# A change to a kernel

A Trainium2 kernel in Tile. Each change is traced through the code before it is run; then its result is given, and at the end why.

## The inputs

From the reference program:

~~~python
kernel_name = 'mk_decoder_postln_d4_seqx_r8_9a095b'
~~~

The reference program's inputs, by name, type and shape:

~~~text
x: float32 [16, 128, 128]
ctx_1024: float32 [16, 128, 128]
mask_BxSxS2_ik1: int32 [16, 128, 128]
mask_BxS2_if1: int32 [16, 128]
L0_attn_W_ih: float32 [80, 128]
L0_attn_W_hh: float32 [80, 20]
L0_attn_b_ih: float32 [80]
L0_attn_b_hh: float32 [80]
L0_attn_W_mu: float32 [3, 20]
L0_attn_b_mu: float32 [3]
L0_attn_W_sig: float32 [1, 20]
L0_attn_b_sig: float32 [1]
L0_xattn_Wq: float32 [128, 128]
L0_xattn_bq: float32 [128]
L0_xattn_Wk: float32 [128, 128]
L0_xattn_bk: float32 [128]
L0_xattn_Wv: float32 [128, 128]
L0_xattn_bv: float32 [128]
L0_xattn_Wo: float32 [128, 128]
L0_xattn_bo: float32 [128]
L0_ffn_g_info: float32 [12, 2, 128]
L0_ffn_W_qkv: float32 [128, 384]
L0_ffn_W_proj: float32 [128, 128]
L0_ffn_b_proj: float32 [128]
L1_attn_Wqkv: float32 [384, 128]
L1_attn_bqkv: float32 [384]
L1_attn_Wout: float32 [128, 128]
L1_attn_bout: float32 [128]
L1_attn_gamma: float32 [128]
L1_attn_beta: float32 [128]
L1_xattn_Wq: float32 [128, 128]
L1_xattn_bq: float32 [128]
L1_xattn_Wk: float32 [128, 128]
L1_xattn_bk: float32 [128]
L1_xattn_Wv: float32 [128, 128]
L1_xattn_bv: float32 [128]
L1_ffn_ln1_g: float32 [128]
L1_ffn_ln1_b: float32 [128]
L1_ffn_w1: float32 [512, 128]
L1_ffn_b1: float32 [512]
L1_ffn_ln2_g: float32 [512]
L1_ffn_ln2_b: float32 [512]
L1_ffn_w2: float32 [128, 512]
L1_ffn_b2: float32 [128]
L2_attn_q_w1: float32 [128, 512]
L2_attn_q_b1: float32 [512]
L2_attn_q_w2: float32 [512, 128]
L2_attn_q_b2: float32 [128]
L2_attn_k_w1: float32 [128, 512]
L2_attn_k_b1: float32 [512]
L2_attn_k_w2: float32 [512, 128]
L2_attn_k_b2: float32 [128]
L2_attn_v_w1: float32 [128, 512]
L2_attn_v_b1: float32 [512]
L2_attn_v_w2: float32 [512, 128]
L2_attn_v_b2: float32 [128]
L2_attn_proj_w: float32 [128, 128]
L2_attn_proj_b: float32 [128]
L2_xattn_Wq: float32 [128, 128]
L2_xattn_bq: float32 [128]
L2_xattn_Wk: float32 [128, 128]
L2_xattn_bk: float32 [128]
L2_xattn_Wv: float32 [128, 128]
L2_xattn_bv: float32 [128]
L2_xattn_Wo: float32 [128, 128]
L2_xattn_bo: float32 [128]
L2_ffn_ln1_g: float32 [128]
L2_ffn_ln1_b: float32 [128]
L2_ffn_w1: float32 [512, 128]
L2_ffn_b1: float32 [512]
L2_ffn_ln2_g: float32 [512]
L2_ffn_ln2_b: float32 [512]
L2_ffn_w2: float32 [128, 512]
L2_ffn_b2: float32 [128]
L3_attn_Wq: float32 [128, 128]
L3_attn_bq: float32 [128]
L3_attn_Wk: float32 [128, 8]
L3_attn_bk: float32 [8]
L3_attn_Wv: float32 [128, 8]
L3_attn_bv: float32 [8]
L3_attn_Wo: float32 [128, 128]
L3_attn_bo: float32 [128]
L3_xattn_ln_m_g: float32 [128]
L3_xattn_ln_m_b: float32 [128]
L3_xattn_ln_l_g: float32 [128]
L3_xattn_ln_l_b: float32 [128]
L3_xattn_Wq: float32 [128, 1024]
L3_xattn_Wkv: float32 [128, 2048]
L3_xattn_Wout: float32 [1024, 128]
L3_ffn_Wg: float32 [8, 128]
L3_ffn_W1: float32 [8, 512, 128]
L3_ffn_b1: float32 [8, 512]
L3_ffn_Wo: float32 [128, 256]
L3_ffn_bo: float32 [128]
~~~

## The kernel

This version passes the check below. Parts that the changes do not touch are left out, as marked.

~~~python
import numpy as _np
import concourse.bass as bass
import concourse.tile as tile
from concourse import mybir
from contextlib import ExitStack
F32 = mybir.dt.float32
F32R = mybir.dt.float32r
BF16 = mybir.dt.bfloat16
I32 = mybir.dt.int32
AF = mybir.ActivationFunctionType
ALU = mybir.AluOpType
AX = mybir.AxisListType
PSUM = bass.MemoryType.PSUM
DRAM = bass.MemoryType.DRAM
B, S, D, H, DK = 16, 128, 128, 16, 8
NG, GB = 4, 4
NT = GB * S
EPS = 1e-5
N2, N3, N4, N8 = 4, 2, 2, 2
NR, NV = 11, 4
NRING = {"M": 2, "E": 2}
SKEW = 3.0
SKEW2 = 6.0
BIG = 1e30
MAGIC = 12582912.0
NH1 = 18
_PERM = _np.array([(2 * hp + j) * DK + d for j in range(2) for d in range(DK) for hp in range(8)])
def _vpad(w):
    return _np.concatenate([w, _np.zeros((w.shape[0], 16), w.dtype)], axis=1)
def _blocks(w):
    k, n = w.shape
    return w.reshape(k // 128, 128, n).transpose(1, 0, 2).reshape(128, -1)
_ROT = _np.array([2, 3, 0, 1])
def layout(i):
    W = {}
    c = _np.ascontiguousarray
# ... lines 37 to 51 left out
    dk = _PERM % DK
    rot = _np.where(dk < 4, (_PERM - dk) + _ROT[dk % 4], _PERM)
    rk = _np.where(dk < 4, _ROT[dk % 4], dk)
    W["l3a"] = _np.concatenate([i["L3_attn_Wq"][:, _PERM], i["L3_attn_Wq"][:, rot],
                                i["L3_attn_Wk"][:, dk], i["L3_attn_Wk"][:, rk],
                                _vpad(_np.tile(i["L3_attn_Wv"], (1, H))), i["L3_attn_Wo"]], 1)
# ... lines 58 to 63 left out
    cols = [("l0x_bq", i["L0_xattn_bq"][_PERM]), ("l0x_bk", i["L0_xattn_bk"][_PERM]),
# ... lines 65 to 69 left out
            ("l2x_bq", i["L2_xattn_bq"][_PERM]), ("l2x_bk", i["L2_xattn_bk"][_PERM]), ("l2x_bv", i["L2_xattn_bv"]),
            ("l3a_bq", i["L3_attn_bq"][_PERM]), ("l3a_bqr", i["L3_attn_bq"][rot]),
            ("l3a_bk", i["L3_attn_bk"][dk]), ("l3a_bkr", i["L3_attn_bk"][rk]), ("l3a_bv", _np.tile(i["L3_attn_bv"], H)),
            ("l3x_gm", i["L3_xattn_ln_m_g"]), ("l3x_bm", i["L3_xattn_ln_m_b"]),
# ... lines 74 to 95 left out
    W = {k: c(v) for k, v in W.items()}
# ... lines 97 to 101 left out
    C = _np.ones((128, S), f)
    Sn = _np.zeros((128, S), f)
    for p in range(128):
        d = int(dk[p])
        if d < 4:
            C[p] = cos[:, d]
            Sn[p] = sin[:, d] * (-1 if d < 2 else 1)
    head = _np.zeros((128, 16), f)
    for p in range(128):
# ... lines 111 to 117 left out
    K = {"id": _np.eye(128, dtype=f),
# ... lines 119 to 130 left out
    W["k16"] = c(_np.tile(((t + 1) / f(128))[None], (16, 1)).astype(f))
# ... lines 132 to 142 left out
class Decoder:
    def __init__(self, ctx, tc, ap, meta):
        self.ctx, self.tc, self.nc, self.ap, self.meta = ctx, tc, tc.nc, ap, meta
        nc = self.nc
        P = lambda n, bufs=1, **k: ctx.enter_context(tc.tile_pool(name=n, bufs=bufs, **k))
        self.cp = P("const")
        self.xp = P("x", 6)
        self.wk = P("work", 2)
        self.sm = P("small", 4)
        self.dp = P("dram", 2, space=DRAM)
        self.ps = P("ps", 8, space=PSUM)
        self.rr = 0
        self.set = 0
        self.done = {}
        self.held = {}
        self.nvp = 0
        self.rot = 0
        cp = self.cp
        kt = cp.tile([128, ap["konst"].shape[1]], F32, name="kt")
        nc.sync.dma_start(kt, ap["konst"])
        self.k = {n: kt[:, o:o + w] for n, (o, w) in meta["konst"].items()}
        self.ident = self.k["id"]
        self.identb = cp.tile([128, 128], BF16, name="identb")
        nc.vector.tensor_copy(self.identb, self.ident)
        self.half = cp.tile([128, 16], F32, name="half")
        nc.vector.memset(self.half, -0.5)
        self.onesf = cp.tile([128, 128], F32, name="onesf")
        nc.vector.memset(self.onesf, 1.0)
        self.onesb = cp.tile([1, 128], BF16, name="onesb")
        nc.vector.memset(self.onesb, 1.0)
        self.cols = cp.tile([128, ap["cols"].shape[1]], F32, name="cols")
# ... lines 174 to 176 left out
        dram = lambda n, sh, dt=BF16: self.dp.tile(sh, dt, name=n, bufs=1)
# ... lines 178 to 187 left out
        self.vp = [cp.tile([128, NH1, 32], F32, name=f"vp{n}") for n in range(NV)]
        for n in range(NV):
            nc.gpsimd.memset(self.vp[n], 0.0)
            for h in range(NH1):
                w = 3 if h == 15 else 1
                nc.gpsimd.memset(self.vp[n][:, h, 24 + h % 3:24 + h % 3 + w], 1.0)
    def T2(self, shape, name, dt=F32):
        return self.wk.tile(shape, dt, name=name, tag=f"T2_{self.set}", bufs=N2)
    def T3(self, shape, name, dt=F32):
        return self.wk.tile(shape, dt, name=name, tag=f"T3_{self.set}", bufs=N3)
    def T4(self, shape, name, dt=F32):
        return self.wk.tile(shape, dt, name=name, tag=f"T4_{self.set}", bufs=N4)
    def T8(self, shape, name, dt=F32):
        return self.wk.tile(shape, dt, name=name, tag=f"T8_{self.set}", bufs=N8)
    def S(self, shape, name, dt=F32, bufs=1):
        return self.sm.tile(shape, dt, name=name, tag=f"{name}_{self.set}", bufs=bufs)
    def bank(self, name="bk", dt=F32, which=None):
        if which is None:
            which, h = "o", self.held.get(self.set)
            if h:
                self.rot += 1
                which = (h * NRING[h] + "o")[self.rot % (NRING[h] + 1)]
        tag, n = (f"own{self.set}", 1) if which == "o" else ("ring" + which, NRING[which])
        return self.ps.tile([128, 512 if dt == F32 else 1024], dt, name=name, tag=tag, bufs=n)
    def acquire(self, which="ME"):
        assert self.set not in self.held
        while True:
            for w in which:
                if w not in self.held.values():
                    self.held[self.set] = w
                    return w
            yield 0.5
    def release(self):
        del self.held[self.set]
    def row(self, n):
        if n not in self._rows:
            o, w = self.meta["rows"][n]
            t = self.cp.tile([128, w], F32, name="r_" + n, tag="R1", bufs=NR)
            self.nc.sync.dma_start(t, self.ap["rows"][:, o:o + w].to_broadcast([128, w]))
            self._rows[n] = t
        return self._rows[n]
    def wide_row(self, n):
        o, w = self.meta["rows"][n]
        t = self.T2([128, w], "r_" + n)
        self.nc.sync.dma_start(t, self.ap["rows"][:, o:o + w].to_broadcast([128, w]))
        return t
    def col(self, n, p=128):
        c = self.meta["cols"][n]
        return self.cols[:p, c:c + 1]
    def scaled_col(self, n, s):
        if n not in self.scol:
            t = self.cp.tile([128, 1], F32, name="sc_" + n)
            self.nc.vector.tensor_scalar(t, self.col(n), s, None, ALU.mult)
            self.scol[n] = t
        return self.scol[n]
    def load(self, src, shape, name, T, dt=F32):
        t = T(shape, name, F32 if dt == F32R else dt)
        self.nc.sync.dma_start(t, src)
        return t.bitcast(F32R) if dt == F32R else t
    def wait(self, n):
        while n not in self.done:
            yield 0.25
        return self.done[n]
    def evac(self, out, in_, eng=None):
        if eng is None:
            self.rr += 1
            eng = "sv"[self.rr % 2]
        if eng == "s":
            self.nc.scalar.copy(out, in_)
        else:
            self.nc.vector.tensor_copy(out, in_)
    def pmul(self, out, in_, s):
        self.nc.gpsimd.tensor_scalar(out, in_, s, 0.0, ALU.mult, ALU.add)
    def psub(self, out, a, b):
        self.nc.gpsimd.tensor_tensor(out, a, b, ALU.subtract)
    def padd(self, out, a, b):
        self.nc.gpsimd.tensor_tensor(out, a, b, ALU.add)
    def transpose4(self, x, eng=None, out=None, dt=F32):
        nc = self.nc
        pt = self.bank("ptr", dt)
        for b in range(GB):
            nc.tensor.transpose(pt[:, b * S:(b + 1) * S], x[:, b, :], self.ident if dt == F32 else self.identb)
        if out is None:
            out = self.T2([128, NT], "xT", dt)
        self.evac(out, pt[:, :NT], eng)
        return out
    def bias_x(self, x, row):
        xb = self.xp.tile([128, GB, D], F32, name="xb", tag=f"xb{self.set}", bufs=1)
        r = self.row(row) if isinstance(row, str) else row
        self.padd(xb, x, r.unsqueeze(1).to_broadcast([128, GB, D]))
        return xb
# ... lines 279 to 292 left out
    def norm(self, out, z, nm, rs, n=GB):
        for b in range(n):
            self.nc.gpsimd.tensor_scalar(out[:, b, :], z[:, b, :], nm[:, b:b + 1], rs[:, b:b + 1], ALU.add, ALU.mult)
    def post_ln(self, z):
        x = self.xp.tile([128, GB, D], F32, name="x", tag=f"x{self.set}", bufs=1)
        self.norm(x, z, *self.stats(z))
        return x
    def resid(self, ps, xb):
        z = self.T2([128, GB, D], "z")
        self.nc.vector.tensor_tensor(z, ps, xb, ALU.add)
        return self.post_ln(z)
    def split3(self, f, ps=None, bias=None, scale=None):
# ... lines 305 to 310 left out
        elif bias is not None:
            nc.scalar.activation(P3[:, 0, :], ps, AF.Identity, bias=bias)
            nc.vector.scalar_tensor_tensor(r, ps, bias, P3[:, 0, :], ALU.add, ALU.subtract)
        else:
            nc.scalar.activation(P3[:, 0, :], ps, AF.Copy, scale=scale)
            nc.vector.scalar_tensor_tensor(r, ps, scale, P3[:, 0, :], ALU.mult, ALU.subtract)
        self.pmul(P3[:, 1, :], r, 1.0)
        self.psub(P3[:, 2, :], r, P3[:, 1, :])
        return P3
    def to_dram(self, P3, which, Dt):
        nc = self.nc
        if which == "q":
            for lo, n, o in ((0, 3, 0), (0, 2, 3), (0, 1, 5)):
                nc.sync.dma_start(Dt[o:o + n].rearrange("s p t -> p s t"), P3[:, lo:lo + n, :])
        else:
            for part, n, o in ((0, 3, 0), (1, 2, 3), (2, 1, 5)):
                nc.sync.dma_start(Dt[o:o + n].rearrange("s p t -> p s t"),
                                  P3[:, part:part + 1, :].to_broadcast([128, n, NT]))
    def from_dram(self, Dt):
        st = self.T8([128, 8, NT], "stk", BF16)
        for j in range(2):
            self.nc.sync.dma_start(st[64 * j:64 * j + 64].rearrange("p h t -> p (h t)"),
                                   Dt.rearrange("s (j d hp) t -> j s d (hp t)", j=2, d=DK)[j])
        return st
    def row_max(self, qs, ks, K=48, add=None):
        nc = self.nc
        mx = self.S([128, GB, 2, 8], "mx")
        yield from self.acquire("M")
        for b in range(GB):
            t = slice(b * S, b * S + S)
# ... lines 341 to 352 left out
            yield 2.5
        self.release()
        mc = self.S([128, GB, 2, 2, 8], "mc", BF16)
        nc.vector.tensor_copy(mc[:, :, :, 0, :], mx)
        nc.vector.tensor_tensor(mc[:, :, :, 1, :], mx, mc[:, :, :, 0, :], ALU.subtract)
        pt = self.bank("ptm", BF16)
# ... lines 359 to 362 left out
        Dm = self.dp.tile([32, NT], BF16, name="Dm", tag=f"Dm{self.set}", bufs=1)
# ... lines 364 to 368 left out
    def exp_half(self, b, i, qs, ks, add=None, post=None):
        nc = self.nc
        t = slice(b * S, b * S + S)
        pT = self.T4([128, 8, S], "pT")
        pv = pT.rearrange("p (h j) q -> p h j q", j=2)
        for j in range(2):
            ps = self.bank("pss", which="E")
            if add is not None:
                nc.tensor.matmul(ps, self.identb, add[b].unsqueeze(1).to_broadcast([128, 4, S]), start=True, stop=True)
            for u in range(4):
                hp = 4 * i + u
                nc.tensor.matmul(ps[:, u * S:(u + 1) * S], ks[64 * j:64 * j + 64, hp, t], qs[64 * j:64 * j + 64, hp, t],
                                 start=add is None, stop=True, skip_group_check=True)
            o = pv[:, :, j, :]
            a = ps.rearrange("p (h q) -> p h q", h=4)
            if post is None:
                nc.scalar.activation(o, a, AF.Exp)
            else:
                post(o, a, j)
        return pT
    def v_into(self):
        self.nvp = (self.nvp + 1) % NV
        vp = self.vp[self.nvp]
        return vp, bass.AP(vp.tensor, vp.offset, [vp.ap[0], [96, 6], [40, 3], [1, 8]])
    def v_proj(self, xT, w, bias=None):
        nc = self.nc
        vs = self.T3([128, GB, 144], "vs")
        for b0 in (0, 2):
            pv = self.bank("pv")
            for bb in range(2):
                b = b0 + bb
                nc.tensor.matmul(pv[:, bb * 144:bb * 144 + 144], xT[:, b * S:(b + 1) * S], w, start=True, stop=True)
            o = vs[:, b0:b0 + 2, :]
            a = pv[:, :288].rearrange("p (b c) -> p b c", b=2)
            if bias is None:
                self.evac(o, a)
            else:
                nc.vector.tensor_tensor(o, a, bias.unsqueeze(1).to_broadcast([128, 2, 144]), ALU.add)
        return vs
    def v_copy(self, vs, b):
        vp, o = self.v_into()
        self.pmul(o, vs[:, b, :].rearrange("p (t i d) -> p t i d", i=3, d=8), 1.0)
        return vp
    def weighted(self, i, pT, vp, po, bb):
        nc = self.nc
        for h in ((0, 3, 6, 1, 4, 7, 2, 5), (8, 9, 12, 15, 10, 13, 11, 14))[i]:
            T = 6 * bb + h // 3
            r, c = 32 * (T % 4), T // 4 * S
            nc.tensor.matmul(po[r:r + 32, c:c + S], vp[:, h, :], pT[:, h - 8 * i, :],
                             start=(T < 4 and h % 3 == 0), stop=(h % 3 == 2 or h == 15), skip_group_check=True)
    def normalise(self, oT, at, b0, den_eps=None):
# ... lines 420 to 425 left out
        if den_eps is not None:
            nc.vector.tensor_scalar(rd, q4[:, :, 24:27], den_eps, None, ALU.add)
            nc.vector.reciprocal(rd, rd)
        else:
            nc.vector.reciprocal(rd, q4[:, :, 24:27])
        nc.vector.tensor_tensor(at[:, b0:b0 + 2, :].rearrange("p b (t i d) -> p (b t) i d", i=3, d=8),
                                q4[:, :, 0:24].rearrange("p t (i d) -> p t i d", d=8),
                                rd.unsqueeze(3).to_broadcast([128, 12, 3, 8]), ALU.mult)
    def out_proj(self, at, n, o, atT=None):
        wo = self.load(self.ap[n][:, o:o + 128], [128, D], "wo", self.T2)
        if atT is None:
            atT = self.transpose4(at[:, :, :128])
        ps = self.bank("pout")
        for b in range(GB):
            self.nc.tensor.matmul(ps[:, b * D:(b + 1) * D], atT[:, b * S:(b + 1) * S], wo, start=True, stop=True)
        return ps.rearrange("p (b d) -> p b d", b=GB)
    def attend(self, qs, ks, vs, add=None, post=None, den_eps=None):
        at = self.T3([128, GB, 144], "at")
        yield from self.acquire("E")
        prev, outs = None, []
        for b in range(GB + 1):
            for i in range(2):
# ... lines 448 to 454 left out
                if prev:
                    pb, pi, pT, pvp = prev
                    if pi == 0 and pb % 2 == 0:
                        po = self.bank("po", which="o")
                    self.weighted(pi, pT, pvp, po, pb % 2)
                    if pi == 1 and pb % 2 == 1:
                        oT = self.T2([128, 384], "oT")
                        self.evac(oT, po[:, :384], "s")
                        outs.append(oT)
                prev = new
                yield 1.2
        self.release()
        for n, oT in enumerate(outs):
            self.normalise(oT, at, 2 * n, den_eps)
        return at
    def proj(self, w, xT):
        ps = self.bank("ppr")
        self.nc.tensor.matmul(ps, w, xT, start=True, stop=True)
        return ps
    def fold_bias(self, wo, bv, row):
        nc = self.nc
        pb = self.bank("pb")
        nc.tensor.matmul(pb[:, :D], bv.to_broadcast([128, 128]), wo, start=True, stop=True)
        r = self.cp.tile([128, D], F32, name="fb_" + row)
        o, w = self.meta["rows"][row]
        nc.sync.dma_start(r, self.ap["rows"][:, o:o + w].to_broadcast([128, w]))
        nc.vector.tensor_tensor(r, pb[:, :D], r, ALU.add)
        self.done["bo_" + row[:3]] = r
    def prep_ctx(self, g, layers):
# ... lines 484 to 506 left out
    def prep(self, layers):
# ... lines 508 to 545 left out
        if 11 in layers:
            for e in range(8):
                yield from self.prep_hl("l3f1", e * 512, 512, f"l3f{e}")
            self.iota8 = self.cp.tile([128, 8], F32, name="iota8")
            for e in range(8):
                nc.vector.memset(self.iota8[:, e:e + 1], 8.0 - e)
            self.hb = self.cp.tile([128, 16], F32, name="hb")
# ... lines 553 to 555 left out
            self.wo3 = self.cp.tile([128, 264], F32, name="wo3")
            nc.sync.dma_start(self.wo3, self.ap["l3fo"])
            self.done["l3f"] = True
        if 9 in layers:
            r8 = DK ** -0.5
            self.cm = self.cp.tile([128, S], BF16, name="cm")
            self.cmT = self.cp.tile([128, S], BF16, name="cmT")
            nc.vector.tensor_scalar(self.cm, self.k["tril"], 1.0, BIG, ALU.subtract, ALU.mult)
            nc.vector.tensor_scalar(self.cmT, self.k["triu"], 1.0, BIG, ALU.subtract, ALU.mult)
            self.cs8 = self.cp.tile([128, 2, S], F32, name="cs8")
# ... lines 566 to 570 left out
    def hilo(self, w, hl):
        nc = self.nc
        nc.scalar.copy(hl[:, 0, :], w)
        self.psub(hl[:, 1, :], w, hl[:, 0, :].bitcast(F32))
    def prep_hl(self, n, o, w, key):
        t = self.load(self.ap[n][:, o:o + w], [128, w], "wst", self.T2)
        hl = self.T4([128, 2, w], "whl", F32R)
        self.hilo(t, hl)
        Dw = self.dram("D" + key, [128, 2, w], F32)
        self.nc.sync.dma_start(Dw, hl.bitcast(F32))
        self.done[key] = Dw
        yield
    def ternary(self, n, dt1, dt2):
        nc = self.nc
        for m, dt in ((0, dt1), (1, dt2)):
# ... lines 586 to 588 left out
            al = self.cp.tile([128, 1], F32, name=f"tqs_{n}{m}")
            pa = self.bank("pa")
            nc.tensor.matmul(pa[:, 0:1], self.onesf, a, start=True, stop=True)
            nc.vector.tensor_scalar(al, pa[:, 0:1], 1.0 / (128 * 512), 1e-5, ALU.mult, ALU.max)
            r = self.S([128, 1], "tqr")
            nc.vector.reciprocal(r, al)
# ... lines 595 to 598 left out
            nc.vector.tensor_scalar(o, t, -1.0, None, ALU.max)
            mem = F32 if dt == F32R else dt
            Dt = self.dram(f"Dt{n}{m}", [128, 512], mem)
            nc.sync.dma_start(Dt, o if mem == dt else o.bitcast(F32))
            self.done[f"{n}{m}"] = Dt, al
            yield
    def ln_T(self, y, gn, bn, hi, lo):
        nc = self.nc
        pt = self.bank("ptr")
        for b in range(GB):
            nc.tensor.transpose(pt[:, b * S:(b + 1) * S], y[:, b, :], self.ident)
        yT = self.T2([128, NT], "yT")
        nc.scalar.activation(yT, pt, AF.Identity, bias=self.col(bn), scale=self.col(gn))
        nc.vector.tensor_copy(hi, yT)
        self.psub(lo, yT, hi.bitcast(F32))
    def lstm(self, x):
        nc = self.nc
        E = 20
        xTs = []
        for g in range(NG):
            self.set = g
            xTs.append(self.transpose4(x[g]))
        lp = self.ctx.enter_context(self.tc.tile_pool(name="lstm", bufs=1))
        wih = self.T2([128, 80], "wih")
        nc.sync.dma_start(wih, self.ap["l0a"])
        whh = lp.tile([22, 80], F32, name="whh")
        nc.sync.dma_start(whh, self.ap["hh"])
        wmu = lp.tile([21, 4], F32, name="wmu")
        nc.sync.dma_start(wmu, self.ap["mu"])
        order = (1, 0, 2, 3)
        wx = lp.tile([128, 4, E], F32, name="wx")
        wh = lp.tile([22, 4, E], F32, name="wh")
        for n, g in enumerate(order):
            s = 1.0 if g == 2 else 0.5
            nc.vector.tensor_scalar(wx[:, n, :], wih[:, g * E:(g + 1) * E], s, None, ALU.mult)
            nc.vector.tensor_scalar(wh[:, n, :], whh[:, g * E:(g + 1) * E], s, None, ALU.mult)
# ... lines 635 to 637 left out
        h0 = lp.tile([22, B], F32, name="h0")
# ... lines 639 to 641 left out
        U = [lp.tile([E, 5, B], F32, name=f"U{n}") for n in range(2)]
        nc.vector.memset(U[0], 0.0)
        TB = 8
        for t0 in range(0, S, TB):
            with self.tc.high_priority():
                pg = self.bank("pg", which="E")
                p4 = pg.rearrange("p (t g b) -> p t g b", g=4, b=B)
                for n in range(4):
# ... lines 650 to 653 left out
                for tt in range(TB):
# ... lines 655 to 660 left out
                    ab = lp.tile([E, 2, B], F32, name="ab", tag="ab", bufs=2)
                    nc.vector.scalar_tensor_tensor(ab, u[:, 0:2, :], 1.0, u[:, 2:4, :], ALU.add, ALU.mult)
                    nc.vector.scalar_tensor_tensor(v[:, 2, :], ab[:, 0, :], 0.5, ab[:, 1, :], ALU.mult, ALU.add)
                    th = lp.tile([E, B], F32, name="th", tag="th", bufs=2)
# ... lines 665 to 674 left out
        sg = lp.tile([128, B], F32, name="sg")
# ... lines 676 to 680 left out
        pt = self.bank("ptw")
# ... lines 682 to 691 left out
        pt = self.bank("ptw")
        nc.tensor.transpose(pt[:, :B], mu, self.ident[:16, :16])
        nmu = lp.tile([128, B], F32, name="nmu")
# ... lines 695 to 722 left out
    def mha_x(self, x, g, li, pre, masks=False):
# ... lines 724 to 728 left out
        W = self.load(self.ap[pre][:, :400], [128, 400], "w_" + pre, self.T3)
# ... lines 730 to 737 left out
        yield from self.wait(f"k{li}_{g}")
        qs, ks = self.from_dram(self.Dq[g]), self.from_dram((self.Dk if li == 1 else self.Dk7)[g])
        yield 20
        yield from self.row_max(qs, ks, add=add)
        at = yield from self.attend(qs, ks, vs, add=addT)
# ... lines 743 to 745 left out
    def l0_masks(self, g):
        nc = self.nc
        mi = self.load(self.ap["mask_BxSxS2_ik1"][g * GB:(g + 1) * GB].rearrange("b q k -> q b k"), [128, GB, S], "mi", self.T2, I32)
        mm = self.T2([128, 2, NT], "mm", BF16)
        mn, mT = mm[:, 0].rearrange("p (b k) -> p b k", b=GB), mm[:, 1]
        nc.vector.tensor_scalar(mn, mi, 0.0, -1e10, ALU.is_equal, ALU.mult)
        self.transpose4(mn, dt=BF16, out=mT)
        return [mn[:, b, :] for b in range(GB)], [mT[:, b * S:(b + 1) * S] for b in range(GB)]
    def l0_qg(self):
        nc = self.nc
        self.k80 = self.cp.tile([80, 136], F32, name="k80")
        nc.sync.dma_start(self.k80, self.ap["k80"])
        qg = self.cp.tile([128, 2, DK, 8], F32, name="qg")
# ... lines 759 to 768 left out
        self.sim = self.cp.tile([128, B], F32, name="sim")
        self.nsim = 0
        self.qg = qg
    def l0_sim(self):
        nc, sim = self.nc, self.sim
        nc.vector.tensor_scalar(sim, sim, 1.0 / H, None, ALU.mult)
        pt = self.bank("pts")
# ... lines 776 to 780 left out
        pt = self.bank("pts")
# ... lines 782 to 792 left out
        pr = self.cp.tile([128, NG, 4, GB], F32, name="pr")
# ... lines 794 to 802 left out
    def l0_ffn(self, x, g):
# ... lines 804 to 807 left out
        k80, qg, sim = self.k80, self.qg, self.sim
        yield from self.acquire()
        W = self.load(self.ap["l0f"][:, :400], [128, 400], "w_l0f", self.T3)
        xT = self.transpose4(x)
        ps = self.proj(W[:, 0:128], xT)
# ... lines 813 to 816 left out
        self.to_dram(self.split3(None, ps, scale=r8), "q", self.Dq[g])
# ... lines 818 to 841 left out
        vs = self.v_proj(xT, W[:, 256:400])
        self.release()
        self.nsim += 1
        if self.nsim == NG:
# ... lines 846 to 849 left out
        pt = self.bank("ptp")
        nc.tensor.transpose(pt[:16, :S], pr[:, g].rearrange("p r b -> p (r b)"), self.ident)
        pb = self.S([16, S], "pb", BF16)
        nc.vector.tensor_copy(pb, pt[:16, :S])
        Dp = self.dp.tile([4, NT], BF16, name="Dp", tag=f"Dp{self.set}", bufs=1)
        nc.sync.dma_start(Dp.rearrange("r (b t) -> (r b) t", b=GB), pb)
        qs, ks = self.from_dram(self.Dq[g]), self.from_dram(self.Dk[g])
        for j in range(2):
# ... lines 858 to 890 left out
        yield from self.row_max(qs, ks, K=50)
        at = yield from self.attend(qs, ks, vs)
# ... lines 893 to 898 left out
    def l1_attn(self, x, g):
        nc = self.nc
        r8 = DK ** -0.5
        W = self.load(self.ap["l1a"][:, :400], [128, 400], "w_l1a", self.T3)
# ... lines 903 to 920 left out
        def post(o, p, j):
            if j == 0:
                nc.vector.tensor_tensor(o, p, tri.unsqueeze(1).to_broadcast([128, 4, S]), ALU.mult)
            else:
                nc.scalar.copy(o, p)
                nc.gpsimd.affine_select(o, o, [[0, 4], [1, S]], ALU.is_ge, 0.0, 0, -1)
        at = yield from self.attend(qs, ks, vs, post=post, den_eps=1e-4)
        ps = self.out_proj(at, "l1a", 400)
# ... lines 929 to 936 left out
    def l1_xattn(self, x, g):
        nc = self.nc
        W = self.load(self.ap["l1x"], [128, 384], "w_l1x", self.T3)
# ... lines 940 to 942 left out
        nc.scalar.activation(k, self.proj(W[:, 128:256], cT), AF.Identity, bias=self.col("l1x_bk"))
        pv = self.bank("pv1")
        for b in range(GB):
            nc.tensor.matmul(pv[:, b * S:(b + 1) * S], cT[:, b * S:(b + 1) * S], W[:, 256:384], start=True, stop=True)
        v = self.T2([128, GB, D], "v1")
        self.evac(v.rearrange("p b d -> p (b d)"), pv)
        mi = self.load(self.ap["mask_BxS2_if1"][g * GB:(g + 1) * GB].rearrange("b s -> (b s)").unsqueeze(0), [1, NT], "mi1", self.T2, I32)
        mrow = self.T3([1, NT], "mrow", BF16)
# ... lines 951 to 955 left out
        nc.vector.tensor_scalar(q, self.proj(W[:, 0:128], xT), self.col("l1x_bq"), D ** -0.5, ALU.add, ALU.mult)
        pS = self.bank("ps1")
        nc.tensor.matmul(pS, self.onesb, mrow, start=True, stop=False, skip_group_check=True)
        for b in range(GB):
            t = slice(b * S, b * S + S)
            nc.tensor.matmul(pS[:, t], q[:, t], k[:, t], start=False, stop=True, skip_group_check=True)
        mx = self.S([128, GB], "mx1")
        nc.vector.tensor_reduce(mx, pS.rearrange("p (b k) -> p b k", b=GB), AX.X, ALU.max, negate=True)
        p = self.T2([128, GB, S], "p1")
        s = self.S([128, GB], "s1")
        for b in range(GB):
            nc.scalar.activation(p[:, b, :], pS[:, b * S:(b + 1) * S], AF.Exp, bias=mx[:, b:b + 1], accum_out=s[:, b:b + 1])
        nc.vector.reciprocal(s, s)
        yield 6
        pT = self.transpose4(p)
        po = self.bank("po1")
        z = self.T2([128, GB, D], "z")
        for b in range(GB):
            t = slice(b * S, b * S + S)
            nc.tensor.matmul(po[:, t], pT[:, t], v[:, b, :], start=True, stop=True)
            nc.vector.scalar_tensor_tensor(z[:, b, :], po[:, t], s[:, b:b + 1], xb[:, b, :], ALU.mult, ALU.add)
        x = self.post_ln(z)
        yield 12
        return x
    def l1_ffn(self, x, g):
# ... lines 981 to 992 left out
        h = self.T8([128, GB, 512], "h")
        yield from self.acquire()
        for b in range(GB):
            t = slice(b * S, b * S + S)
# ... lines 997 to 1000 left out
            nc.scalar.activation(h[:, b, :], h[:, b, :], AF.Gelu)
        self.release()
        yield 6
        self.norm(h, h, *self.stats(h))
        yield 6
        t2 = self.load(D2, [128, 512], "t2", self.T2)
        hT = self.T8([128, 4, NT], "hT")
        yield from self.acquire()
        for k in range(4):
            pt = self.bank("pth")
# ... lines 1011 to 1013 left out
            if k % 2:
                yield 3
        po = self.bank("pof", which="o")
        self.release()
        for b in range(GB):
            for k in range(4):
                nc.tensor.matmul(po[:, b * D:(b + 1) * D], hT[:, k, b * S:(b + 1) * S], t2[:, 128 * k:128 * k + 128],
                                 start=k == 0, stop=k == 3)
        z = self.T2([128, GB, D], "z")
        nc.vector.scalar_tensor_tensor(z.rearrange("p b d -> p (b d)"), po, a2, xb.rearrange("p b d -> p (b d)"), ALU.mult, ALU.add)
        x = self.post_ln(z)
        yield 12
        return x
    def mm3(self, ps, wh, wl, xh, xl, first=True, last=True):
        nc = self.nc
        nc.tensor.matmul(ps, wh, xh, start=first, stop=False)
        nc.tensor.matmul(ps, wh, xl, start=False, stop=False)
        nc.tensor.matmul(ps, wl, xh, start=False, stop=last)
    def xT_hilo(self, x):
        nc = self.nc
        pt = self.bank("ptr")
        for b in range(GB):
            nc.tensor.transpose(pt[:, b * S:(b + 1) * S], x[:, b, :], self.ident)
        hi = self.T2([128, NT], "hi", F32R)
        lo = self.T2([128, NT], "lo", F32R)
        nc.scalar.copy(hi, pt)
        nc.vector.tensor_tensor(lo, pt, hi.bitcast(F32), ALU.subtract)
        return hi, lo
    def l2_attn(self, x, g):
# ... lines 1043 to 1046 left out
        vs = None
        lk = yield from self.acquire()
        for n, nm in enumerate("qkv"):
            Dw = yield from self.wait(f"l2a{n}")
# ... lines 1051 to 1056 left out
            for k in range(4):
                ph = self.bank("ph", which=lk)
                self.mm3(ph, w1[:, 0, k * 128:k * 128 + 128], w1[:, 1, k * 128:k * 128 + 128], xh, xl)
                nc.scalar.activation(h[:, k, :], ph, AF.Gelu, bias=self.col(f"l2a_{nm}1{k}"))
                if k % 2:
                    yield 3
            if nm == "v":
                vs = self.T3([128, GB, 144], "vs")
                for b0 in (0, 2):
                    pv = self.bank("pv2")
                    for bb in range(2):
                        b = b0 + bb
                        for k in range(4):
                            nc.tensor.matmul(pv[:, bb * 144:bb * 144 + 144], h[:, k, b * S:(b + 1) * S], w2[:, k * 144:k * 144 + 144], start=k == 0, stop=k == 3)
                    self.evac(vs[:, b0:b0 + 2, :].rearrange("p b c -> p (b c)"), pv[:, :288])
                    yield 2
            else:
                pp = self.bank("pp", which="o")
                for k in range(4):
                    nc.tensor.matmul(pp, w2[:, k * 128:k * 128 + 128], h[:, k, :], start=k == 0, stop=k == 3)
                bias = self.scaled_col("l2a_q2", r8) if nm == "q" else self.col("l2a_k2")
                self.to_dram(self.split3(None, pp, bias), nm, (self.Dq, self.Dk)[n][g])
                yield 4
        self.release()
        qs, ks = self.from_dram(self.Dq[g]), self.from_dram(self.Dk[g])
        yield 10
        yield from self.row_max(qs, ks)
        at = yield from self.attend(qs, ks, vs)
# ... lines 1085 to 1100 left out
    def l2_ffn(self, x, g):
# ... lines 1102 to 1117 left out
        h = self.T8([128, GB, 512], "h")
        yield from self.acquire()
        for b in range(GB):
            ph = self.bank("ph")
            nc.tensor.matmul(ph, qT[:, b * S:(b + 1) * S], t1, start=True, stop=True)
            nc.vector.scalar_tensor_tensor(h[:, b, :], ph, s1[:, b:b + 1], c1, ALU.mult, ALU.add)
            nc.scalar.activation(h[:, b, :], h[:, b, :], AF.Gelu)
        self.release()
        yield 6
        self.norm(h, h, *self.stats(h))
# ... lines 1128 to 1136 left out
        qT = self.T4([128, 4, NT], "qT4", BF16)
        yield from self.acquire()
        for k in range(4):
            self.transpose4(q[:, :, 128 * k:128 * k + 128], out=qT[:, k, :], dt=BF16)
        po = self.bank("pof", which="o")
        self.release()
        z = self.T2([128, GB, D], "z")
        for b in range(GB):
            for k in range(4):
                nc.tensor.matmul(po[:, b * D:(b + 1) * D], qT[:, k, b * S:(b + 1) * S], t2[:, 128 * k:128 * k + 128],
                                 start=k == 0, stop=k == 3)
            nc.vector.scalar_tensor_tensor(z[:, b, :], po[:, b * D:(b + 1) * D], m[:, b:b + 1], xb[:, b, :], ALU.mult, ALU.add)
        x = self.post_ln(z)
        yield 12
        return x
    def l3_attn(self, x, g):
        nc = self.nc
        yield from self.wait("l3a")
        W = self.load(self.ap["l3a"][:, :656], [128, 656], "w_l3a", self.T3)
# ... lines 1156 to 1164 left out
            nc.vector.scalar_tensor_tensor(v4(f), v4(p0), self.col(b0), cs(c), ALU.add, ALU.mult)
            nc.vector.scalar_tensor_tensor(v4(e), v4(p1), self.col(b1), cs(s), ALU.add, ALU.mult)
            self.padd(f, f, e)
            self.to_dram(self.split3(f), "qk"[n], (self.Dq, self.Dk)[n][g])
            yield 6
        vs = self.v_proj(xT, W[:, 512:656])
        qs, ks = self.from_dram(self.Dq[g]), self.from_dram(self.Dk[g])
        yield 12
        yield from self.row_max(qs, ks, add=[self.cm] * GB)
        at = yield from self.attend(qs, ks, vs, add=[self.cmT] * GB)
        x = self.resid(self.out_proj(at, "l3a", 656), xb)
        yield 12
        return x
    def l3_xattn(self, x, g):
        nc = self.nc
        Dh = yield from self.wait(f"ch{g}")
        khl = self.T8([128, 2, GB, 2, S], "khl", F32R)
        for e in range(2):
            nc.sync.dma_start(khl[:, e, :, 0, :].bitcast(F32), Dh[:, e].rearrange("p (b t) -> p b t", b=GB))
        kh, kl = khl[:, 0], khl[:, 1]
        y = self.T2([128, GB, D], "y")
        self.norm(y, x, *self.stats(x))
        pt = self.bank("ptr")
        for b in range(GB):
            nc.tensor.transpose(pt[:, b * S:(b + 1) * S], y[:, b, :], self.ident)
        yT = self.T2([128, NT], "yT")
        nc.scalar.activation(yT, pt, AF.Identity, bias=self.col("l3x_bl"), scale=self.col("l3x_gl"))
        yv = yT.rearrange("p (b t) -> p b t", b=GB)
        nc.vector.tensor_copy(kh[:, :, 1, :], yv)
        self.psub(kl[:, :, 1, :], yv, kh[:, :, 1, :].bitcast(F32))
        yield 10
        Dm = yield from self.wait("mh")
        z = self.T2([128, GB, D], "z")
        for ho in range(2):
            oT = self.T8([128, 4, NT], "oT3")
            for hq in range(2):
                n = 2 * ho + hq
                Dv = yield from self.wait(f"l3v{n}")
                wv = self.load(Dv, [128, 2, 256], "wv3", self.T3, F32R)
                for b0 in (0, 2):
                    lk = yield from self.acquire()
                    vs = self.T4([128, 2, 2, 256], "v3")
                    for bb in range(2):
                        pv = self.bank("pv3", which=lk)
                        b = b0 + bb
                        for c2 in range(2):
                            o = pv[:, c2 * 256:c2 * 256 + 256]
                            nc.tensor.matmul(o, kh[:, b, c2, :], wv[:, 0, :], start=True, stop=False)
                            nc.tensor.matmul(o, kl[:, b, c2, :], wv[:, 0, :], start=False, stop=False)
                            nc.tensor.matmul(o, kh[:, b, c2, :], wv[:, 1, :], start=False, stop=True)
                        self.evac(vs[:, bb].rearrange("p c n -> p (c n)"), pv)
                    yield 2.5
                    po = self.bank("po3", which="o")
                    for hp in range(2):
                        m = self.load(Dm[2 * n + hp], [128, 2, 2, 128], "m3", self.T3, F32R)
                        tt = self.T4([128, 2, 2, 256], "t3", F32R)
                        pt = self.bank("pt3", which=lk)
                        for u in range(2):
                            self.mm3(pt[:, u * 256:u * 256 + 256], m[:, 0, u, :], m[:, 1, u, :], kh[:, b0:b0 + 2, 1, :], kl[:, b0:b0 + 2, 1, :])
                        nc.scalar.copy(tt[:, 0].rearrange("p u t -> p (u t)"), pt)
                        nc.vector.tensor_tensor(tt[:, 1].rearrange("p u t -> p (u t)"), pt, tt[:, 0].rearrange("p u t -> p (u t)").bitcast(F32), ALU.subtract)
                        for bb in range(2):
                            b = b0 + bb
                            t = slice(bb * S, bb * S + S)
                            wc = slice((2 * hp + bb) * S, (2 * hp + bb) * S + S)
                            kf = kh[:, b].rearrange("p c t -> p (c t)")
                            klf = kl[:, b].rearrange("p c t -> p (c t)")
                            pS = self.bank("pS3", which=lk)
                            for u in range(2):
                                o = pS[:, u * 256:(u + 1) * 256]
                                nc.tensor.matmul(o, tt[:, 0, u, t], kf, start=True, stop=False)
                                nc.tensor.matmul(o, tt[:, 1, u, t], kf, start=False, stop=False)
                                nc.tensor.matmul(o, tt[:, 0, u, t], klf, start=False, stop=True)
                            mx = self.S([128, 2], "mx3", bufs=3)
                            nc.vector.tensor_reduce(mx, pS.rearrange("p (h k) -> p h k", h=2), AX.X, ALU.max, negate=True)
                            p = self.T2([128, 2, 256], "p3")
                            s = self.S([128, 2], "s3", bufs=3)
                            for u in range(2):
                                nc.scalar.activation(p[:, u, :], pS[:, u * 256:(u + 1) * 256], AF.Exp, bias=mx[:, u:u + 1], accum_out=s[:, u:u + 1])
                            nc.vector.reciprocal(s, s)
                            for u in range(2):
                                self.pmul(p[:, u, :], p[:, u, :], s[:, u:u + 1])
                            pt = self.bank("ptp3", which=lk)
                            for u in range(2):
                                for c2 in range(2):
                                    nc.tensor.transpose(pt[:, (2 * u + c2) * S:(2 * u + c2 + 1) * S], p[:, u, c2 * S:(c2 + 1) * S], self.ident)
                            pT = self.T2([128, 4, S], "pT3")
                            self.evac(pT.rearrange("p a t -> p (a t)"), pt)
                            for c2 in range(2):
                                for u in range(2):
                                    hv = (2 * hp + u) * 64
                                    nc.tensor.matmul(po[64 * u:64 * u + 64, wc], vs[:, bb, c2, hv:hv + 64], pT[:, 2 * u + c2, :],
                                                     start=(c2 == 0 and hp == 0 and bb == 0), stop=c2 == 1, skip_group_check=True)
                            yield 2.5
                    self.release()
                    self.evac(oT[:, 2 * hq:2 * hq + 2, b0 * S:b0 * S + 256], po.rearrange("p (k t) -> p k t", k=2))
                    wo = self.load(self.ap["l3xo"][:, 512 * ho:512 * ho + 512], [128, 512], "wo3", self.T2)
            pf = self.bank("pf3", which="o")
            for b in range(GB):
                for hp in range(4):
                    nc.tensor.matmul(pf[:, b * D:(b + 1) * D], oT[:, hp, b * S:(b + 1) * S], wo[:, hp * 128:(hp + 1) * 128], start=hp == 0, stop=hp == 3)
            nc.vector.tensor_tensor(z, pf.rearrange("p (b d) -> p b d", b=GB), x if ho == 0 else z, ALU.add)
            yield 3
        x = self.post_ln(z)
        yield 12
        return x
    def l3_ffn(self, x, g):
        nc = self.nc
        yield from self.wait("l3f")
        wo = self.wo3
        pt = self.bank("ptr")
        for b in range(GB):
            nc.tensor.transpose(pt[:, b * S:(b + 1) * S], x[:, b, :], self.ident)
        xT = self.T3([128, NT], "xT")
        xh = self.T2([128, NT], "hi", F32R)
        xl = self.T2([128, NT], "lo", F32R)
        nc.scalar.copy(xT, pt)
        nc.vector.tensor_copy(xh, xT)
        self.psub(xl, xT, xh.bitcast(F32))
        pg = self.bank("pg8")
        for b in range(GB):
            nc.tensor.matmul(pg[:, b * 8:(b + 1) * 8], xT[:, b * S:(b + 1) * S], wo[:, 256:264], start=True, stop=True)
        sh = [128, GB, 8]
        gt, at = self.T3([128, 384], "gt"), [0]
        def T(n, s=sh):
            w = s[1] * (s[2] if len(s) == 3 else 1)
            a = gt[:, at[0]:at[0] + w]
            at[0] += w
            return a.rearrange("p (b e) -> p b e", b=GB) if len(s) == 3 else a
        bc = lambda a: a.unsqueeze(2).to_broadcast(sh)
        p3 = pg[:, :32].rearrange("p (b e) -> p b e", b=GB)
# ... lines 1296 to 1325 left out
        cb = self.S(sh, "gc")
        for n in range(2):
            nc.vector.tensor_tensor(vals[n], vals[n], sm2, ALU.mult)
            nc.vector.tensor_tensor(hot[n], hot[n], bc(vals[n]), ALU.mult)
        nc.vector.tensor_tensor(cb, hot[0], hot[1], ALU.add)
        cs = T("gt", [128, GB])
        nc.vector.tensor_reduce(cs, cb, AX.X, ALU.add)
        z = self.T2([128, GB, D], "z")
        bo = self.row("l3f_bo")
        for b in range(GB):
            nc.vector.scalar_tensor_tensor(z[:, b, :], bo, cs[:, b:b + 1], x[:, b, :], ALU.mult, ALU.add)
        yield 10
        for e in range(8):
            Dw = yield from self.wait(f"l3f{e}")
            w1 = self.load(Dw, [128, 2, 512], "w3f", self.T4, F32R)
            yield from self.acquire()
            gs = self.T8([128, 2, NT], "g3")
            for k in range(2):
                pa, pb = self.bank("pa3"), self.bank("pb3")
                ka, kb = slice(k * 128, k * 128 + 128), slice(256 + k * 128, 384 + k * 128)
                self.mm3(pb, w1[:, 0, kb], w1[:, 1, kb], xh, xl)
                self.mm3(pa, w1[:, 0, ka], w1[:, 1, ka], xh, xl)
                s = self.T2([128, NT], "sg3")
                nc.scalar.activation(s, pb, AF.Tanh, bias=self.hb[:, 2 * e + k:2 * e + k + 1], scale=0.5)
                nc.gpsimd.tensor_scalar(s, s, 0.5, 0.5, ALU.mult, ALU.add)
                nc.vector.scalar_tensor_tensor(gs[:, k, :], pa, self.col(f"l3f_b{e}{k}"), s, ALU.add, ALU.mult)
                yield 2
            self.release()
            py = self.bank("py", which="o")
            for b in range(GB):
                for k in range(2):
                    nc.tensor.matmul(py[:, b * D:(b + 1) * D], gs[:, k, b * S:(b + 1) * S], wo[:, k * 128:k * 128 + 128], start=k == 0, stop=k == 1)
            for b in range(GB):
                nc.vector.scalar_tensor_tensor(z[:, b, :], py[:, b * D:(b + 1) * D], cb[:, b, e:e + 1], z[:, b, :], ALU.mult, ALU.add)
            yield 2
        return self.post_ln(z)
    def group(self, g, x, layers, out):
        fs = {0: self.l0_attn, 2: self.l0_ffn, 3: self.l1_attn, 4: self.l1_xattn, 5: self.l1_ffn, 6: self.l2_attn,
              8: self.l2_ffn, 9: self.l3_attn, 10: self.l3_xattn, 11: self.l3_ffn}
        yield from self.wait("prep")
        if min(layers) > 0:
            yield SKEW * g
        for li in sorted(layers):
            if li == 1:
                x = yield from self.mha_x(x, g, li, "l0x", True)
            elif li == 7:
                x = yield from self.mha_x(x, g, li, "l2x")
            else:
                x = yield from fs[li](x, g)
        self.nc.sync.dma_start(out[g * GB:(g + 1) * GB].rearrange("b t d -> t b d"), x)
        yield
def build(tc, ap, out, meta, layers=range(12)):
    nc = tc.nc
    with ExitStack() as ctx:
        d = Decoder(ctx, tc, ap, meta)
        layers = set(layers)
        xs = []
        for g in range(NG):
            d.set = g
            x = d.xp.tile([128, GB, D], F32, name="x", tag=f"x{g}", bufs=1)
            nc.sync.dma_start(x, ap["x"][g * GB:(g + 1) * GB].rearrange("b t d -> t b d"))
# ... lines 1387 to 1393 left out
        while threads:
            t = min(threads, key=lambda t: t[0])
            d.set = t[2]
            if d.set < 0:
                n += 1
                d.set = n % 3
            try:
                c = next(t[1])
                t[0] += 1.0 if c is None else c
            except StopIteration:
                threads.remove(t)
_DIRECT = ("x", "ctx_1024", "mask_BxSxS2_ik1", "mask_BxS2_if1")
def kernel(**inputs):
# ... lines 1407 to 1413 left out
    ap = {n: nc.dram_tensor("in_" + n, a.shape, mybir.dt.from_np(a.dtype), kind="ExternalInput").ap() for n, a in arrays.items()}
    out = nc.dram_tensor("out_0", (B, S, D), F32, kind="ExternalOutput").ap()
# ... lines 1416 to 1420 left out
~~~

## The check

Each version is built for the chip and then run in the instruction-level simulator with its race detector on. The run must end, and the outputs must be finite and agree with the reference within bounds. A version can fail by a data race, a semaphore race, a deadlock, NaN or inf, wrong values, a read of memory that it has not written, or a refusal by the build. The simulator fills memory that was never written with NaN and refuses most reads of bytes that still belong to an earlier tile. Tile gives a tile its slot at its first write; tiles of one tag take their slots in the order in which the code first writes them, while other ready work may be reordered; a deadlock over slots is found when the kernel is built.

## Change 1, to the kernel above

~~~diff
--- before.py
+++ after.py
@@ -18,7 +18,7 @@
 EPS = 1e-5
 N2, N3, N4, N8 = 4, 2, 2, 2
 NR, NV = 11, 4
-NRING = {"M": 2, "E": 2}
+RING = {"M": "01", "E": "23"}
 SKEW = 3.0
 SKEW2 = 6.0
 BIG = 1e30
@@ -155,6 +155,8 @@
         self.set = 0
         self.done = {}
         self.held = {}
+        self.nring = {}
+        self.two = {}
         self.nvp = 0
         self.rot = 0
         cp = self.cp
@@ -202,13 +204,18 @@
     def S(self, shape, name, dt=F32, bufs=1):
         return self.sm.tile(shape, dt, name=name, tag=f"{name}_{self.set}", bufs=bufs)
     def bank(self, name="bk", dt=F32, which=None):
+        h = self.held.get(self.set)
         if which is None:
-            which, h = "o", self.held.get(self.set)
-            if h:
+            which = "o"
+            if h or self.set in self.two:
                 self.rot += 1
-                which = (h * NRING[h] + "o")[self.rot % (NRING[h] + 1)]
-        tag, n = (f"own{self.set}", 1) if which == "o" else ("ring" + which, NRING[which])
-        return self.ps.tile([128, 512 if dt == F32 else 1024], dt, name=name, tag=tag, bufs=n)
+                which = "o" if self.rot % (len(RING[h]) + 1 if h else 2) == 0 else h or self.two[self.set]
+        tag = f"own{self.set}"
+        if which != "o":
+            r = RING.get(which) or which
+            n = self.nring[which] = self.nring.get(which, 0) + 1
+            tag = "ring" + r[n % len(r)]
+        return self.ps.tile([128, 512 if dt == F32 else 1024], dt, name=name, tag=tag, bufs=1)
     def acquire(self, which="ME"):
         assert self.set not in self.held
         while True:
@@ -1177,6 +1184,7 @@
         return x
     def l3_xattn(self, x, g):
         nc = self.nc
+        self.two[g] = str(g)
         Dh = yield from self.wait(f"ch{g}")
         khl = self.T8([128, 2, GB, 2, S], "khl", F32R)
         for e in range(2):
@@ -1202,10 +1210,9 @@
                 Dv = yield from self.wait(f"l3v{n}")
                 wv = self.load(Dv, [128, 2, 256], "wv3", self.T3, F32R)
                 for b0 in (0, 2):
-                    lk = yield from self.acquire()
                     vs = self.T4([128, 2, 2, 256], "v3")
                     for bb in range(2):
-                        pv = self.bank("pv3", which=lk)
+                        pv = self.bank("pv3")
                         b = b0 + bb
                         for c2 in range(2):
                             o = pv[:, c2 * 256:c2 * 256 + 256]
@@ -1214,11 +1221,11 @@
                             nc.tensor.matmul(o, kh[:, b, c2, :], wv[:, 1, :], start=False, stop=True)
                         self.evac(vs[:, bb].rearrange("p c n -> p (c n)"), pv)
                     yield 2.5
-                    po = self.bank("po3", which="o")
+                    po = self.bank("po3")
                     for hp in range(2):
                         m = self.load(Dm[2 * n + hp], [128, 2, 2, 128], "m3", self.T3, F32R)
                         tt = self.T4([128, 2, 2, 256], "t3", F32R)
-                        pt = self.bank("pt3", which=lk)
+                        pt = self.bank("pt3")
                         for u in range(2):
                             self.mm3(pt[:, u * 256:u * 256 + 256], m[:, 0, u, :], m[:, 1, u, :], kh[:, b0:b0 + 2, 1, :], kl[:, b0:b0 + 2, 1, :])
                         nc.scalar.copy(tt[:, 0].rearrange("p u t -> p (u t)"), pt)
@@ -1229,7 +1236,7 @@
                             wc = slice((2 * hp + bb) * S, (2 * hp + bb) * S + S)
                             kf = kh[:, b].rearrange("p c t -> p (c t)")
                             klf = kl[:, b].rearrange("p c t -> p (c t)")
-                            pS = self.bank("pS3", which=lk)
+                            pS = self.bank("pS3")
                             for u in range(2):
                                 o = pS[:, u * 256:(u + 1) * 256]
                                 nc.tensor.matmul(o, tt[:, 0, u, t], kf, start=True, stop=False)
@@ -1244,7 +1251,7 @@
                             nc.vector.reciprocal(s, s)
                             for u in range(2):
                                 self.pmul(p[:, u, :], p[:, u, :], s[:, u:u + 1])
-                            pt = self.bank("ptp3", which=lk)
+                            pt = self.bank("ptp3")
                             for u in range(2):
                                 for c2 in range(2):
                                     nc.tensor.transpose(pt[:, (2 * u + c2) * S:(2 * u + c2 + 1) * S], p[:, u, c2 * S:(c2 + 1) * S], self.ident)
@@ -1256,10 +1263,9 @@
                                     nc.tensor.matmul(po[64 * u:64 * u + 64, wc], vs[:, bb, c2, hv:hv + 64], pT[:, 2 * u + c2, :],
                                                      start=(c2 == 0 and hp == 0 and bb == 0), stop=c2 == 1, skip_group_check=True)
                             yield 2.5
-                    self.release()
                     self.evac(oT[:, 2 * hq:2 * hq + 2, b0 * S:b0 * S + 256], po.rearrange("p (k t) -> p k t", k=2))
                     wo = self.load(self.ap["l3xo"][:, 512 * ho:512 * ho + 512], [128, 512], "wo3", self.T2)
-            pf = self.bank("pf3", which="o")
+            pf = self.bank("pf3")
             for b in range(GB):
                 for hp in range(4):
                     nc.tensor.matmul(pf[:, b * D:(b + 1) * D], oT[:, hp, b * S:(b + 1) * S], wo[:, hp * 128:(hp + 1) * 128], start=hp == 0, stop=hp == 3)
@@ -1270,6 +1276,7 @@
         return x
     def l3_ffn(self, x, g):
         nc = self.nc
+        self.two[g] = str(g)
         yield from self.wait("l3f")
         wo = self.wo3
         pt = self.bank("ptr")
@@ -1338,7 +1345,6 @@
         for e in range(8):
             Dw = yield from self.wait(f"l3f{e}")
             w1 = self.load(Dw, [128, 2, 512], "w3f", self.T4, F32R)
-            yield from self.acquire()
             gs = self.T8([128, 2, NT], "g3")
             for k in range(2):
                 pa, pb = self.bank("pa3"), self.bank("pb3")
@@ -1350,8 +1356,7 @@
                 nc.gpsimd.tensor_scalar(s, s, 0.5, 0.5, ALU.mult, ALU.add)
                 nc.vector.scalar_tensor_tensor(gs[:, k, :], pa, self.col(f"l3f_b{e}{k}"), s, ALU.add, ALU.mult)
                 yield 2
-            self.release()
-            py = self.bank("py", which="o")
+            py = self.bank("py")
             for b in range(GB):
                 for k in range(2):
                     nc.tensor.matmul(py[:, b * D:(b + 1) * D], gs[:, k, b * S:(b + 1) * S], wo[:, k * 128:k * 128 + 128], start=k == 0, stop=k == 1)
~~~

### Trace

1. The diff, hunk by hunk.
 - Constants: `NRING` (two counts) becomes `RING = {"M": "01", "E": "23"}` (strings of tag digits).
 - `__init__`: new dictionaries `nring` and `two`.
 - `bank`: every PSUM tile now has `bufs=1`; the tags are `own{set}` and `ring0` to `ring3`. A set listed in `two` rotates between `own` and `ring{set}` without holding a ring.
 - `l3_xattn`: `self.two[g] = str(g)`; `acquire` and `release` go away; `pv3`, `po3`, `pt3`, `pS3`, `ptp3` and `pf3` are all called without `which`.
 - `l3_ffn`: the same setting; `acquire` and `release` go away; `py` loses `which="o"`.

2. Space. The pool is `self.ps = P("ps", 8, space=PSUM)`. The old tags were four `own` of one buffer plus `ringM` and `ringE` of two each, 8 in all. The new tags are `own0` to `own3` and `ring0` to `ring3`, one each, again 8. A tile is 512 F32 or 1024 BF16, both 2048 bytes, one bank. The Trainium skill's PSUM page gives 8 banks of 2 KiB per partition, so this fits exactly.

3. Names and values in `bank`. With `which="E"`, `RING.get("E")` is "23"; the counter starts at 1, so the tags run `ring3`, `ring2`, `ring3`. With `which="M"` they run `ring1`, `ring0`. With a set in `two`, say set 1, `which` is "1", `RING.get("1")` is None, `r` is "1" and `n % 1` is 0, giving `ring1`. For a holder, `len(RING[h]) + 1` is 3, so one call in three goes to `own`, as with the old string of three. If `h` is None and the set is in `two`, the modulus is 2. `RING[h]` is evaluated only where `h` is set, so there is no KeyError. Whether a left-out line still uses `NRING` cannot be seen. No fault in the printed name handling.

4. Do callers that hold a ring still work in themselves? `attend` asks for `po` with `which="o"` and `exp_half` for `pss` with `which="E"`. `po` stays on `own{g}` while the scores go through `ring2` and `ring3`, so the long-lived accumulator has a tag to itself. `l2_attn` likewise uses `lk` for `ph` and "o" for `pp`. `l1_ffn` takes `pof` with "o" after its transposes are evacuated. These close.

5. `l3_xattn`, short-lived tiles. Its set holds nothing on arrival, because every layer printed releases after `acquire`. So each `bank` call does `self.rot += 1` and picks `own{g}` on an even `rot`, `ring{g}` on an odd one. `ptr` names its bank the same way. Each `pv3` is evacuated by `self.evac(vs[:, bb]..., pv)` before its next use is needed. With two banks and `pv3` twice, the second waits at most for an earlier evacuation, which needs nothing later. This closes.

6. `po3` is different. Question: can any tile that must complete before `po` is drained fall on the bank that `po` holds? `po = self.bank("po3")` fixes its tag at the call; the slot is taken at the first write, the first `nc.tensor.matmul(po[64 * u:64 * u + 64, wc], ...)`. It is read by `self.evac(oT[...], po...)` after both `hp` and both `bb`, so its slot is given back only after that evacuation.

7. By hand for g=0, first `n`, `b0=0`, assuming for the numbers that `rot` is 10 when `po3` is asked and no other thread runs between. `po3`: rot 11, `ring0`. hp=0 `pt3`: rot 12, `own0`. bb=0 `pS3`: rot 13, `ring0`; `po` is not yet written, so `pS3` precedes it in the code's first-write order and takes the slot. bb=0 `ptp3`: rot 14, `own0`; evacuated into `pT`. Then `po` is first written and occupies `ring0` once `pS3` has been read by the reductions and the Exp.

8. Trip bb=1. `pS3`: rot 15, `ring0`. Its first matmul needs the single `ring0` slot, which `po` holds. `po` is freed after its evacuation, which follows the bb=1 matmuls into `po`. Those read `pT`, copied from `ptp3`, transposed from `p`, which is the Exp of this same `pS3`. So `pS3` waits for `po` and `po` waits for `pS3`.

9. Does another value of `rot` avoid this? Other threads may change `rot` at `yield 2.5`, so `pS3` may start on either parity. Between `pS3` and `ptp3` within one `bb` trip there is no `yield`: the printed lines are matmuls, `tensor_reduce`, two `activation` calls, `reciprocal`, `pmul`, and tiles from `T2` and `S`. None of them calls `bank`. The two therefore get consecutive values of `rot`, one on `own{g}`, the other on `ring{g}`. `po` sits on one of these two. In bb=1 of hp=0 exactly one of the pair lands on the bank of `po`. If it is `pS3`, step 8 applies. If it is `ptp3`, its transposes wait for `po`, while the bb=1 matmuls into `po` need `pT` copied from that `ptp3`: the same cycle. With `bufs=1` there is no spare slot. A schedule that reorders ready work cannot help, since the dependencies are on data and slots.

10. Was it closed before? The old code put `po3` on "o" and the rest on `which=lk`, a ring of two buffers, with the set's own thread not using `own` during the loop. The diff removes exactly that separation.

11. Sharing across groups. A group in `two` uses `ring{g}` without `acquire`, while another may hold "M" or "E" over the same tag. Tile orders tiles of one tag by slot releases, so this is a further slot-wait risk, not a race. In `l3_ffn`, `pa3` and `pb3` are consecutive and so on different banks; `py` is asked after both are read, so it closes there.

12. Ranking. The cycle of steps 8 and 9 arises in the first `po3` period of every group in layer 10, for both parities of `rot`, so it is certain on every schedule. It concerns slots, so it is found while the kernel is built, before values or races can be examined. The other risk in step 11 is only possible. The forecast is a deadlock over the `po3` slot.

Verdict before the run: it deadlocks (chance of passing: 3 in 100).

### Result

The version deadlocked.

~~~text
DeadlockException: Deadlock detected!
Tile m3_14920 (needed by I-14921, InstDMACopy from kernel.py::252) is waiting for a slot of tag 'T3_0' of pool 'work' (bufs=2); all of that tag's slots are held by m3_14657, wv3_14377.
Tile pS3_14556 (needed by I-14557, InstMatmult from kernel.py::1242) is waiting for a slot of tag 'ring0' of pool 'ps' (bufs=1); all of that tag's slots are held by po3_14469.
Tile m3_15281 (needed by I-15282, InstDMACopy from kernel.py::252) is waiting for a slot of tag 'T3_1' of pool 'work' (bufs=2); all of that tag's slots are held by m3_15013, wv3_14808.
Tile m3_15743 (needed by I-15744, InstDMACopy from kernel.py::252) is waiting for a slot of tag 'T3_2' of pool 'work' (bufs=2); all of that tag's slots are held by m3_15414, wv3_15120.
Tile pS3_14959 (needed by I-14960, InstMatmult from kernel.py::1242) is waiting for a slot of tag 'ring1' of pool 'ps' (bufs=1); all of that tag's slots are held by po3_14879.
Tile pS3_15320 (needed by I-15321, InstMatmult from kernel.py::1242) is waiting for a slot of tag 'own2' of pool 'ps' (bufs=1); all of that tag's slots are held by po3_15218.
Tile m3_16297 (needed by I-16298, InstDMACopy from kernel.py::252) is waiting for a slot of tag 'T3_3' of pool 'work' (bufs=2); all of that tag's slots are held by m3_15936, wv3_15587.
Tile pS3_15802 (needed by I-15803, InstMatmult from kernel.py::1242) is waiting for a slot of tag 'ring3' of pool 'ps' (bufs=1); all of that tag's slots are held by po3_15680.
If the tiles on a line above must be live at the same time, raise bufs= for their tag or give some of them another tag.
  line 1421, in kernel: with tile.TileContext(nc, schedule_with_timeline_sim=True) as tc:
~~~

## Trying a fix

Step 9 found this: `pS3_14556` waits for `ring0` behind `po3_14469`, likewise on `ring1`, `own2`, `ring3`; `T3_0` to `T3_3` queue behind it. `po3` needs a bank that `pt3`, `pS3`, `ptp3` avoid: fixed `own` against `ring{g}` keeps the acquire-free pair.

~~~diff
--- before.py
+++ after.py
@@ -1222,9 +1222,9 @@
                         self.evac(vs[:, bb].rearrange("p c n -> p (c n)"), pv)
                     yield 2.5
-                    po = self.bank("po3")
+                    po = self.bank("po3", which="o")
                     for hp in range(2):
                         m = self.load(Dm[2 * n + hp], [128, 2, 2, 128], "m3", self.T3, F32R)
                         tt = self.T4([128, 2, 2, 256], "t3", F32R)
-                        pt = self.bank("pt3")
+                        pt = self.bank("pt3", which=self.two[g])
                         for u in range(2):
                             self.mm3(pt[:, u * 256:u * 256 + 256], m[:, 0, u, :], m[:, 1, u, :], kh[:, b0:b0 + 2, 1, :], kl[:, b0:b0 + 2, 1, :])
@@ -1237,5 +1237,5 @@
                             kf = kh[:, b].rearrange("p c t -> p (c t)")
                             klf = kl[:, b].rearrange("p c t -> p (c t)")
-                            pS = self.bank("pS3")
+                            pS = self.bank("pS3", which=self.two[g])
                             for u in range(2):
                                 o = pS[:, u * 256:(u + 1) * 256]
@@ -1252,5 +1252,5 @@
                             for u in range(2):
                                 self.pmul(p[:, u, :], p[:, u, :], s[:, u:u + 1])
-                            pt = self.bank("ptp3")
+                            pt = self.bank("ptp3", which=self.two[g])
                             for u in range(2):
                                 for c2 in range(2):
~~~

While `po3` is live on `own{g}`, `pt3`, `pS3` and `ptp3` pass one after another through `ring{g}`, each read out before the next is first written and before any yield. `pv3`, `pf3` and `py` may still rotate, since no accumulator is live there. The total stays 8 banks. Remaining risks are a left-out preparation thread whose tiles fall on both tags of a set, and layer 11, which the deadlock may have hidden. Both look small. Chance of passing: 87 in 100.

The patched version passed the check.

The run confirms that with `po3` on `own{g}` and the other three on `ring{g}`, this check passes with no second fault behind the first; the patched version was not run on a chip. The patch cures the fault and keeps the acquire-free pair. It gives up the two-bank rotation of `pt3`, `pS3` and `ptp3`, and so the overlap of one tile's read-out with the next one's matmuls. No run tested the four lines singly.

## Why change 1 failed

The deciding rule is the slot rule of the check, met by the code's one-buffer tags: a tile takes the single slot of its tag at its first write, and a later tile of that tag waits for its last use. An accumulator may therefore share a one-buffer tag with no tile that is first written after it and on which its own completion depends; a tile written and read out before the accumulator's first write, such as the first `pS3` of step 7, does no harm. Before the change, `po3` on "o" and `which=lk` for the others kept them apart.

On a chip. The build stops while the instructions are being ordered, so no program exists and nothing reaches a chip.

The trace in hindsight. The forecast was right, and steps 8 and 9 decided it. Step 7's numbers recount: `rot` 11, 13 and 15 give `ring0`, 12 and 14 give `own0`; `own2` in the message shows a group whose `po3` drew the other parity, which step 9 allowed for. The `T3` waiters went unmentioned.

Step 4 leaned on left-out lines where it said the `l1_ffn` transposes "are evacuated". Step 11's doubt, that a group uses `ring{g}` without `acquire` while another holds that ring, also stands in the patched version, which passed with it. So does the rotation of `pv3`, `pf3` and `py`, in line with steps 5 and 11, which let `pv3` and `py` close.

To carry over. When PSUM tiles move to rotating one-buffer tags, list each tile that stays live across other requests, here `po3`, and check for every parity of the counter that no tile which is first written after it, and on which its completion depends, can draw the same tag.
